# A change to a kernel

A Trainium2 kernel in raw Bass. Each change is traced through the code before it is run; then its result is given, and at the end why.

## The inputs

From the reference program:

~~~python
kernel_name = 'mk_flamingo_gated_d2_seqx_r8_be4e16'
~~~

The reference program's inputs, by name, type and shape:

~~~text
x: float32 [4, 512, 128]
ctx_1024: float32 [4, 77, 128]
mask_SxS2_ik0: int32 [512, 77]
g_xattn: float32 [2]
g_ffn: float32 [2]
L0_xattn_Wq: float32 [128, 128]
L0_xattn_Wkv: float32 [128, 256]
L0_xattn_Wo: float32 [128, 128]
L0_xattn_bo: float32 [128]
L0_ffn_Wr: float32 [128, 8]
L0_ffn_br: float32 [8]
L0_ffn_W1: float32 [8, 128, 256]
L0_ffn_b1: float32 [8, 256]
L0_ffn_W2: float32 [8, 256, 128]
L0_ffn_b2: float32 [8, 128]
L1_xattn_Wq: float32 [128, 128]
L1_xattn_bq: float32 [128]
L1_xattn_Wk: float32 [128, 128]
L1_xattn_bk: float32 [128]
L1_xattn_Wv: float32 [128, 128]
L1_xattn_bv: float32 [128]
L1_xattn_Wo: float32 [128, 128]
L1_xattn_bo: float32 [128]
L1_ffn_w_gate: float32 [8, 128]
L1_ffn_w_gate_proj: float32 [8, 256, 128]
L1_ffn_w_up_proj: float32 [8, 256, 128]
L1_ffn_w_down_proj: float32 [8, 128, 256]
~~~

## The kernel

This version passes the check below. Parts that the changes do not touch are left out, as marked.

~~~python
from contextlib import ExitStack
import concourse.bass as bass
from concourse import mybir
F32 = mybir.dt.float32
F32R = mybir.dt.float32r
BF16 = mybir.dt.bfloat16
I32 = mybir.dt.int32
ALU = mybir.AluOpType
ACT = mybir.ActivationFunctionType
AX = mybir.AxisListType
P = 128
D = 128
LAYERS = 2
NB, SEQ, KEYS = 4, 512, 77
TPB = SEQ // P
NT = NB * TPB
TOKENS = NB * SEQ
HEADS, HD = 16, 8
GROUPS, HPG = 4, 4
GK = HPG * KEYS
KT = 3
KROWS = 103
KSIZE = [min(KROWS, GK - KROWS * j) for j in range(KT)]
NS = KT * GROUPS
SCALE = float(HD) ** -0.5
EPS = 1e-5
E, HID = 8, 256
HC = HID // P
MASKED = -1e30
CLAMP = 1e25
SLOTS = 8
ROWS = 14
SHORT = 4
LAG_UP, LAG_DOWN, LAG_OUT = 1, 3, 4
CHOICES = [1, 2]
PARTS = 4
PART_NB = 2
PART_TOKENS = PART_NB * SEQ
TILES = [(PART_TOKENS * CHOICES[p // 2] + E * (P - 1)) // P for p in range(PARTS)]
FIRST = [sum(TILES[:p]) for p in range(PARTS)]
REGION = PART_TOKENS + P
BLOCKS = REGION // P
EXPERT_BLOCKS = PART_TOKENS // P
DUMMY = E * BLOCKS
FILL_AT = [9, 12]
PAY = D + 2
ROW = [D, PAY]
FW = [2 * HID + D + HC, 3 * HID]
NOROW = 1 << 20
C_ID, C_COS, C_SIN = 0, P, P + SEQ
C_HM = C_SIN + SEQ
C_HMV = C_HM + HPG
C_U = C_HMV + KT * 32
C_DESC = C_U + P
C_EB = C_DESC + E
C_K128 = C_EB + E
C_LT = C_K128 + EXPERT_BLOCKS
C_J = C_LT + E * E
C_END = C_J + max(TILES)
C_FRONT = P
W_Q, W_QR, W_K, W_KR, W_V, W_O, W_BV, W_BO = [D * i for i in range(8)]
W_R = 8 * D
W_BR = W_R + E
W_BQ = W_BR + E
W_BK = W_BQ + 1
W_END = W_BK + 1
SCORE_BANKS, RING = 2, 3
AUG_KEY = 32
AT = {
    "gather": 0, "results": 0, "stats": -26, "normalise": -25, "bias": 9, "maxima": -12, "turn": -22, "project": -20, "high": -19, "low": -19,
    "split": -3, "augment": -2, "weigh0": 5, "weigh1": 9, "weigh2": 13, "sums": 13, "den": 15, "widen": 15, "rden": 17,
    "output": 18, "stats2": 19, "normalise2": 23, "turn2": 23, "router": 25, "route_exp": 26, "ranks": 28,
    "plan": 30, "scatter0": 29, "scatter1": 31, "scatter2": 34, "scatter3": 35,
}
PLANNED = {"ranks": 27, "plan": 28}
PLANNED_LATER = {"ranks": 27, "plan": 28, "scatter0": 28, "scatter1": 29, "scatter2": 30, "scatter3": 31}
TAIL = {
    "den": 14, "widen": 14, "rden": 16, "output": 17, "stats2": 18, "normalise2": 20, "turn2": 20, "router": 22, "route_exp": 23,
    "ranks": 24, "plan": 25, "scatter0": 25, "scatter1": 25, "scatter2": 26, "scatter3": 26,
}
LAST = NS * (NB - 1)
SECOND = 95
RETURNED_FRONT = [
    {"gather": 70, "results": 77, "stats": 77, "normalise": 78, "turn": 79, "project": 80, "high": 81, "low": 81, "maxima": 85,
     "split": 93, "augment": 93},
    {"gather": 73, "results": 82, "stats": 82, "normalise": 83, "turn": 85, "project": 87, "high": 88, "low": 88},
    {"gather": 90, "results": 99, "stats": 99, "normalise": 101, "turn": 102, "project": 103, "high": 104, "low": 104},
    {"gather": 93, "results": 104},
]
UNITS = [1, 2, 2, 2, 1, 2, 2, 2, 1, 1]
UNITS_ALONE = [2] * 8
UNITS_SECOND = [2, 2, 2, 3, 2, 3, 2]
OPENING = {
    0: {"stats": -26, "normalise": -25, "turn": -22, "project": -20, "high": -19, "low": -18, "spread": -17},
    1: {"stats": -20, "normalise": -17, "turn": -15, "project": -2, "high": -1, "low": 0, "maxima": 3},
}
K_COPIES, Q_COPIES = (6, 4), (1, 0)
TILE_AT = [51, 70, SECOND + 51, SECOND + 77]
WEIGHTS_AHEAD, ROWS_AHEAD = 5, 7
FIRST_ROWS = [-1, -1, -1, -5]
RETURN_AT = TILE_AT[2] + TILES[2] + LAG_OUT + 4
END = TILE_AT[3] + TILES[3] + LAG_OUT
STEPS = range(AT["stats"], END + 2 * NB + 1)
KEYS_AT = [-21, LAST + 12]
KEYS_SPREAD_AT = [-20, LAST + 14]
VALUES_AT = [[-1, 0, 1], [LAST + 26, LAST + 28, LAST + 30]]
BLOCKS_BY_ACT_AT = [-19, LAST + 25]
BLOCKS_BY_DVE_AT = [-19, LAST + 27]
SET_UP_AT = -1
MASK_AT = 2
AUG_AT = -10
def at_step(n, stage):
    l, b = divmod(n, NB)
    if l and stage in RETURNED_FRONT[b]:
        return RETURNED_FRONT[b][stage]
    if n in OPENING and stage in OPENING[n]:
        return OPENING[n][stage]
    if l == 0 and stage.startswith("scatter"):
        return at_step(b // PART_NB * PART_NB + PART_NB - 1, "plan") + 1 + 2 * (b % PART_NB) + int(stage[-1]) // 2
    if b == PART_NB - 1 and stage in (PLANNED if n < NB else PLANNED_LATER):
        return SECOND * l + NS * b + (PLANNED if n < NB else PLANNED_LATER)[stage]
    if stage == "spread":
        return None
    return SECOND * l + NS * b + (TAIL[stage] if b == NB - 1 and stage in TAIL else AT[stage])
def due(stage, k):
    return [n for n in range(LAYERS * NB) if at_step(n, stage) == k]
def score_tiles(k):
    return [(NB * l + (k - SECOND * l) // NS, (k - SECOND * l) % NS) for l in range(LAYERS) if 0 <= k - SECOND * l < NB * NS]
def max_units(k):
    found = []
    for n in range(LAYERS * NB):
        units = UNITS_ALONE if n == NB else UNITS_SECOND if n == 1 else UNITS
        i = k - at_step(n, "maxima")
        if 0 <= i < len(units):
            found += [(n, sum(units[:i]) + u) for u in range(units[i])]
    return found
def part_of(n):
    return n // PART_NB
def plans(k):
    return [p for p in range(PARTS) if at_step(PART_NB * p + PART_NB - 1, "plan") == k]
def tile_steps(k):
    return [(p, k - TILE_AT[p]) for p in range(PARTS) if 0 <= k - TILE_AT[p] <= TILES[p] - 1 + LAG_OUT]
def layer_of(j):
    return int(j >= FIRST[2])
def bcast(ap, axis, n):
    ap = ap.unsqueeze(axis)
    shape = list(ap.shape)
    shape[axis] = n
    return ap.broadcast_to(shape)
def two_layers(nc, x_in, ctx_in, ctxk_in, mask_in, gates_in, w0_in, w1_in, f0_in, f1_in, const_in, aug_in, ids_in, pad_in, out):
    w_in, f_in = [w0_in, w1_in], [f0_in, f1_in]
    with ExitStack() as ctx:
        def sb(name, shape, dt=F32):
            return ctx.enter_context(nc.sbuf_tensor(name, shape, dt))
        def pb(name):
            return ctx.enter_context(nc.psum_tensor(name, [P, 512], F32))
        def sem(name):
            return ctx.enter_context(nc.semaphore(name))
        routed = [nc.dram_tensor(f"routed{p}", ((DUMMY + 1 if p // 2 else TILES[p]) * P, ROW[p // 2]), F32, kind="Internal").ap() for p in range(PARTS)]
        expert_out = nc.dram_tensor("expert_out", (CHOICES[1] * TOKENS, D), F32, kind="Internal").ap()
        x = sb("x", [P, NT, D])
        cst = sb("cst", [P, C_END])
        ident = cst[:, C_ID:C_ID + P]
        cos, sin = cst[:, C_COS:C_COS + SEQ], cst[:, C_SIN:C_SIN + SEQ]
        hm = cst[:, C_HM:C_HM + HPG]
        hmv = cst[:, C_HMV:C_HMV + KT * 32].rearrange("p (j c) -> p j c", j=KT)
        desc, ebase = cst[:, C_DESC:C_DESC + E], cst[:, C_EB:C_EB + E]
        probs = sb("probs", [P, NS, SEQ])
        fw = sb("fw", [P, SLOTS, max(FW)])
        spare = probs[:, :, :].rearrange("p s c -> p (s c)")
        augf = spare[:, 0:GROUPS * GK]
        aug = sb("aug", [P, GROUPS, GK], F32R)
        ids = sb("ids", [P, 2, NT], I32)
        pad = sb("pad", [P, PAY])
        cx4 = sb("cx4", [P, NB, HPG, KEYS])
        select = sb("select", [P, GROUPS, 10, 32], F32R)
        maski = sb("maski", [P, TPB, KEYS], I32)
        gates = sb("gates", [P, 4])
        tg = sb("tg", [P, 4])
        w = [sb(f"w{l}", [P, W_END]) for l in range(LAYERS)]
        prefix16 = sb("prefix16", [P, P], BF16)
        ones16 = sb("ones16", [P, P], BF16)
        half = sb("half", [P, TPB])
        kr1 = sb("kr1", [P, NB * KEYS])
        khl = [sb(f"khl{i}", [P, NB * KEYS], F32R) for i in range(2)]
        ksp = spare[:, GROUPS * GK:2 * GROUPS * GK]
        ks = sb("ks", [P, GROUPS, NB, GK], F32R)
        ks_by_head = ks[:, :, :, :].rearrange("p g b c -> p (g b) c")
        vb = sb("vb", [P, KT, NB, D])
        tgbo = [sb(f"tgbo{l}", [P, D]) for l in range(LAYERS)]
        st = sb("st", [P, TPB, 6])
        mv = sb("mv", [P, TPB, 2])
        ve = sb("ve", [P, TPB])
        rstd = sb("rstd", [P, TPB])
        nrm = sb("nrm", [P, TPB, D])
        nT = sb("nT", [P, SEQ])
        qr1 = sb("qr1", [P, SEQ])
        qr2 = sb("qr2", [P, SEQ])
        qhl = [[sb(f"qhl{h}_{i}", [P, SEQ], F32R) for i in range(2)] for h in range(2)]
        qs = [sb(f"qs{i}", [P, GROUPS, SEQ], F32R) for i in range(3)]
        negm = sb("negm", [P, TPB, HEADS])
        negmh = sb("negmh", [P, TPB, HEADS], F32R)
        augt = [sb(f"augt{l}", [P, TPB, P]) for l in range(LAYERS)]
        augT = [sb(f"augT{i}", [P, SEQ], F32R) for i in range(2)]
        maskT = sb("maskT", [P, SEQ], F32R)
        nums = sb("nums", [P, SEQ])
        dens = sb("dens", [P, SEQ])
        rd = sb("rd", [P, TPB, HEADS])
        rdx = dens
        att = sb("att", [P, SEQ])
        st2 = sb("st2", [P, TPB, 6])
        mv2 = sb("mv2", [P, TPB, 2])
        ve2 = sb("ve2", [P, TPB])
        rstd2 = sb("rstd2", [P, TPB])
        pay = [sb(f"pay{c}", [P, 2 * TPB, PAY]) for c in range(2)]
        nT2 = sb("nT2", [P, SEQ])
        lg = sb("lg", [P, TPB, E])
        lg2 = sb("lg2", [P, TPB, E])
        wt = sb("wt", [P, TPB, E])
        wm = sb("wm", [P, TPB])
        mx = [sb(f"mx{i}", [P, TPB]) for i in range(2)]
        oh = [sb(f"oh{i}", [P, TPB, E], BF16) for i in range(2)]
        ohs = sb("ohs", [P, TPB, E], BF16)
        chosen = sb("chosen", [P, PART_NB, TPB, E], BF16)
        place = sb("place", [P, PART_NB, TPB])
        first_row = sb("first_row", [P, E])
        moved = sb("moved", [P, PART_NB * TPB, E])
        offset = sb("offset", [P, PART_NB * TPB])
        run = [sb(f"run{p}", [P, PART_NB + 1, E], BF16) for p in range(PARTS)]
        tally = sb("tally", [P, E])
        shifted = sb("shifted", [P, TPB, E])
        expd = sb("expd", [P, TPB, E])
        se = sb("se", [P, TPB])
        re = sb("re", [P, TPB])
        rk = sb("rk", [P, TPB, E])
        ginv = sb("ginv", [P, TPB])
        slotf = sb("slotf", [P, TPB])
        slot = [sb(f"slot{c}", [P, NT], I32) for c in range(2)]
        gt = sb("gt", [P, E, EXPERT_BLOCKS])
        tiles = sb("tiles", [P, E])
        cumx = sb("cumx", [P, E, E])
        cum = sb("cum", [P, E])
        le = sb("le", [P, max(TILES), E])
        let = sb("let", [P, max(TILES), E])
# ... lines 245 to 264 left out
        turn_bank = [ps_n, ps_d]
        vtmp = [yin[0], [probs[:, NS // 2 + j, :] for j in range(KT)]]
        kr2, cxk = yin[0][2][:, 0:NB * KEYS], yin[0][3][:, 0:NB * KEYS]
        ld_x = [sem(f"ld_x{b}") for b in range(NB)]
# ... lines 269 to 293 left out
        pay2_ok = sem("pay2_ok")
        sh_ok, ex_ok, ohs_ok, slot_ok, scattered = sem("sh_ok"), sem("ex_ok"), sem("ohs_ok"), sem("slot_ok"), [sem(f"scattered{n}") for n in range(LAYERS * NB)]
        meta_ok = sem("meta_ok")
        s_dve, s_act, s_pool = sem("s_dve"), sem("s_act"), sem("s_pool")
# ... lines 298 to 300 left out
        f_put = [sem(f"f_put{i}") for i in range(ROWS)]
        y_ld = [[[sem(f"y_ld{l}_{b}_{c}") for c in range(CHOICES[l])] for b in range(NB)] for l in range(LAYERS)]
        x_ok, o_put = sem("x_ok"), sem("o_put")
        block = ctx.enter_context(nc.Block())
        def pay_rows(n):
            return slice((n % 2) * TPB, (n % 2 + 1) * TPB)
        def pay_of(n):
            return pay[0 if n >= NB else part_of(n)]
        def by_dma(n):
            return len(range(n % 3 or 3, n + 1, 3))
        opening_bank = [ps_s[0], ps_s[1], ps_n, ps_d]
        def score_tile(s):
            return s // GROUPS, s % GROUPS
        class Count:
            def __init__(self, n=0):
                self.n = n
            def next(self):
                self.n += 1
                return self.n - 1
        def turn_step(p, t):
            return sum(TILES[q] + LAG_DOWN for q in range(p)) + t
        def loaded(j):
            before = range(j % ROWS, j, ROWS)
            return r_ld[j % ROWS], 16 * (1 + sum(1 if layer_of(m) else 2 for m in before))
        def returned(j):
            if layer_of(j):
                return f_put[j % ROWS], 16 * len([m for m in range(j % ROWS, j + 1, ROWS) if layer_of(m)])
            return r_ld[j % ROWS], 32 * len(range(j % ROWS, j + 1, ROWS))
        def last_tiles(p):
            return range(FIRST[p] + TILES[p] - ROWS, FIRST[p] + TILES[p])
        def weights_of(j):
            return fw[:, j % SLOTS, :]
        def rows_of(j):
            return xt[:, j % ROWS, :]
        def return_at(b):
            return RETURN_AT + 3 * b if b < PART_NB else END + b
        @block.sync
        def _(sp):
            sp.dma_start(x[:, 0:TPB, :], x_in[:, 0:TPB, :]).then_inc(ld_x[0], 16)
            sp.dma_start(cst[:, 0:C_FRONT], const_in[:, 0:C_FRONT]).then_inc(ld_id, 16)
            sp.dma_start(cxk[:, :], ctxk_in).then_inc(ld_k, 16)
            sp.dma_start(w[0][:, 0:W_V], w_in[0][:, 0:W_V]).then_inc(ld_qk, 16)
            sp.dma_start(cst[:, C_FRONT:C_END], const_in[:, C_FRONT:C_END]).then_inc(ld_c, 16)
            sp.dma_start(x[:, TPB:2 * TPB, :], x_in[:, TPB:2 * TPB, :]).then_inc(ld_x[1], 16)
            sp.dma_start(w[0][:, W_V:W_END], w_in[0][:, W_V:W_END]).then_inc(ld_w[0], 16)
            sp.dma_start(augf, aug_in).then_inc(ld_aug, 16)
            sp.dma_start(cx4[:, :, :, :], ctx_in).then_inc(ld_kv, 16)
            sp.dma_start(maski[:, :, :], mask_in).then_inc(ld_m, 16)
            for b in range(2, NB):
                sp.dma_start(x[:, b * TPB:(b + 1) * TPB, :], x_in[:, b * TPB:(b + 1) * TPB, :]).then_inc(ld_x[b], 16)
            sp.dma_start(ids[:, :, :], ids_in).then_inc(ld_i, 16)
            sp.dma_start(pad[:, :], pad_in).then_inc(ld_pad, 16)
            def spread_q(n):
                if n >= 3:
                    sp.wait_ge(sc_full, NS * (n - 2))
                for g in range(GROUPS):
                    for half, ready in enumerate((qh_ok, ql_ok)):
                        if g == 0:
                            sp.wait_ge(ready, n + 1)
                        for c in range(2):
                            rows = 64 * c + 32 * half
                            sp.dma_start(qs[n % 3][rows:rows + 32, g, :].bitcast(F32), qhl[half][n % 2][32 * g:32 * g + 32, :].bitcast(F32)).then_inc(qspread[n % 3][g], 16)
            def dummy_rows():
                sp.wait_ge(ld_pad, 16)
                for p in range(PARTS // 2, PARTS):
                    sp.dma_start(routed[p][DUMMY * P:(DUMMY + 1) * P, :], pad[:, :]).then_inc(padded[p], 16)
            def pad_rows(p):
                sp.wait_ge(pad_ok, p - PARTS // 2 + 1)
                _, offsets = nc.values_load_multi_w_load_instructions(
                    pad_at[p][0:1, :], engines=(mybir.EngineType.SP,), min_val=0, max_val=(DUMMY - 1) * P * PAY,
                    skip_runtime_bounds_check_because="no expert has more rows than a part has tokens")
                for e in range(E):
                    at = offsets[e]
                    sp.dma_start(routed[p].rearrange("k c -> (k c)")[bass.ds(at, P * PAY)].rearrange("(p c) -> p c", p=P), pad[:, :]).then_inc(padded[p], 16)
            weights_at, rows_from = [{}, {}, {}, {}], [{}, {}, {}, {}]
            def offsets(p, row, t, count, last):
                _, values = nc.values_load_multi_w_load_instructions(
                    meta[p][0:1, row, t:t + count], engines=(mybir.EngineType.SP,), min_val=0, max_val=last,
                    skip_runtime_bounds_check_because="plan clamps it")
                return {t + i: v for i, v in enumerate(values)}
            def load_weights(p, t):
                l, j = p // 2, FIRST[p] + t
                if t == 0:
                    sp.wait_ge(meta_ok, p + 1)
                    if p == 0:
                        for q in range(PARTS // 2):
                            sp.wait_ge(filled[q], 16)
                if t % SLOTS == 0:
                    weights_at[p].update(offsets(p, 0, t, min(SLOTS, TILES[p] - t), (E - 1) * P * FW[l]))
                if j >= SLOTS:
                    sp.wait_ge(f_y, j - SLOTS + 1)
                sp.dma_start(weights_of(j)[:, 0:FW[l]], f_in[l].rearrange("e p f -> (e p f)")[bass.ds(weights_at[p][t], P * FW[l])].rearrange("(p f) -> p f", p=P)).then_inc(w_ld[j % SLOTS], 16)
            def load_rows(p, t):
                j = FIRST[p] + t
                if p // 2 and t % SLOTS == 0:
                    rows_from[p].update(offsets(p, 1, t, min(SLOTS, TILES[p] - t), DUMMY * P * PAY))
                if t == 0:
                    for n in range(PART_NB * p, PART_NB * (p + 1)):
                        sp.wait_ge(scattered[n], 16 * TPB * CHOICES[p // 2])
                    if p // 2:
                        sp.wait_ge(padded[p], 16 * (E + 1))
                if j >= ROWS:
                    sp.wait_ge(*returned(j - ROWS))
                sp.dma_start(rows_of(j)[:, 0:ROW[p // 2]], tile_rows(p, t)).then_inc(r_ld[j % ROWS], 16)
            def tile_rows(p, t):
                if p // 2 == 0:
                    return routed[p][t * P:(t + 1) * P, :]
                size = P * PAY
                return routed[p].rearrange("k c -> (k c)")[bass.ds(rows_from[p][t], size)].rearrange("(p c) -> p c", p=P)
            def keep_tile(p, t):
                j = FIRST[p] + t
                sp.wait_ge(f_y, j + 1)
                sp.dma_start(tile_rows(p, t), rows_of(j)[:, 0:D]).then_inc(r_ld[j % ROWS], 16)
            def load_results(b):
                p = part_of(NB + b)
                if b % PART_NB == 0:
                    for j in last_tiles(p):
                        sp.wait_ge(*returned(j))
                    sp.wait_ge(pv_ok, KT * NB * LAYERS)
                for c in range(CHOICES[1]):
                    src = expert_out[c * TOKENS + b * SEQ:c * TOKENS + (b + 1) * SEQ, :].rearrange("(t p) d -> p t d", p=P)
                    if not c:
                        sp.wait_ge(x_ok, b + 1)
                    sp.dma_start(yin[c][b].rearrange("p (t c) -> p t c", c=D), src).then_inc(y_ld[1][b][c], 16)
            def store(b):
                sp.wait_ge(x_ok, NB + b + 1)
                sp.dma_start(out[:, b * TPB:(b + 1) * TPB, :], x[:, b * TPB:(b + 1) * TPB, :]).then_inc(o_put, 16)
            for k in STEPS:
                for p in plans(k):
                    if p // 2:
                        pad_rows(p)
                for b in range(NB):
                    if k == return_at(b):
                        load_results(b)
                    if k == return_at(b) + 5:
                        store(b)
                for p in range(PARTS):
                    planned = at_step(PART_NB * p + PART_NB - 1, "plan")
                    if p < 2 and LAG_OUT <= k - TILE_AT[p] < TILES[p] + LAG_OUT:
                        keep_tile(p, k - TILE_AT[p] - LAG_OUT)
                    for t in range(TILES[p]):
                        if k == max(planned, TILE_AT[p] + t - WEIGHTS_AHEAD):
                            load_weights(p, t)
                    for t in range(TILES[p]):
                        if k == TILE_AT[p] + max(FIRST_ROWS[p], t - ROWS_AHEAD):
                            load_rows(p, t)
                for n in due("low", k):
                    if n:
                        spread_q(n)
                    if n == 1:
                        sp.dma_start(w[1][:, :], w_in[1]).then_inc(ld_w[1], 16)
                        dummy_rows()
            sp.wait_ge(o_put, 16 * NB)
        @block.gpsimd
        def _(pool):
            chain = Count()
            def link(ins):
                ins.then_inc(s_pool, 1)
                pool.wait_ge(s_pool, chain.next() + 1)
            nc.gpsimd.memset(select[:, :, :, :].bitcast(F32), 0.0).then_inc(s_select, 1)
            nc.gpsimd.memset(half[:, :], -0.5)
            nc.gpsimd.memset(ones16[:, :], 1.0)
            for l in range(LAYERS):
                nc.gpsimd.memset(augt[l][:, :, :], 0.0)
            for p in range(PARTS):
                last = nc.gpsimd.memset(run[p][:, 0, :], 0.0)
            last.then_inc(s_const, 1)
            def power(var, ve_, rstd_, done, n):
                pool.wait_ge(var, n + 1)
                link(nc.gpsimd.tensor_scalar(ve_[:, :], (mv if var is var1 else mv2)[:, :, 1], EPS, None, ALU.add))
                nc.gpsimd.tensor_tensor(rstd_[:, :], ve_[:, :], half[:, :], ALU.pow).then_inc(done, 1)
            def add_q(n):
                pool.wait_ge(rot_ok, n + 1)
                if n:
                    pool.wait_ge(ql_ok, n)
                nc.gpsimd.tensor_tensor(qr1[:, :], qr1[:, :], qr2[:, :], ALU.add).then_inc(q_ok, 1)
            def add_bias(n):
                l, b = divmod(n, NB)
                pool.wait_ge(s_tgbo, l + 1)
                pool.wait_ge(nrm_ok, n + 1)
                xb = x[:, b * TPB:(b + 1) * TPB, :]
                nc.gpsimd.tensor_tensor(xb, xb, bcast(tgbo[l][:, :], 1, TPB), ALU.add).then_inc(xb_ok, 1)
            def scatter(n, i):
                l, b = divmod(n, NB)
                if i == 0:
                    pool.wait_ge(slot_ok, PARTS // 2 + n - NB + 1 if l else part_of(n) + 1)
                    if l == 0:
                        pool.wait_ge(filled[part_of(n)], 16)
                    if l:
                        pool.wait_ge(pay2_ok, n - NB + 1)
                for c in range(CHOICES[l]):
                    t = b * TPB + i
                    pool.indirect_dma_start(
                        out=routed[part_of(n)], out_offset=bass.IndirectOffsetOnAxis(ap=slot[c][:, t:t + 1], axis=0),
                        in_=(pay[c] if l else pay_of(n))[:, (b % 2) * TPB + i, 0:ROW[l]], in_offset=None).then_inc(scattered[n], 16)
            def second_copy(n):
                at = pay_rows(n)
                pool.wait_ge(nrm2_ok, n + 1)
                pool.wait_ge(scattered[n - 2], 16 * TPB * CHOICES[(n - 2) // NB])
                nc.gpsimd.tensor_copy(pay[1][:, at, 0:D], pay[0][:, at, 0:D]).then_inc(pay2_ok, 1)
            last_row = pool.alloc_register("last_row")
            pool.reg_mov(last_row, CHOICES[1] * TOKENS - 1)
            def put_tile(p, t):
                j = FIRST[p] + t
                pool.wait_ge(f_y, j + 1)
                pool.indirect_dma_start(
                    out=expert_out, out_offset=bass.IndirectOffsetOnAxis(ap=rows_of(j)[:, D:D + 1].bitcast(I32), axis=0),
                    in_=rows_of(j)[:, 0:D], in_offset=None, bounds_check=last_row, oob_is_err=False).then_inc(f_put[j % ROWS], 16)
            def gather(b):
                p = part_of(b)
                if b % PART_NB == 0:
                    for j in last_tiles(p):
                        pool.wait_ge(*returned(j))
                if b == 0:
                    pool.wait_ge(s_vb, KT)
                for i in range(TPB):
                    t = b * TPB + i
                    pool.indirect_dma_start(
                        out=yin[0][b][:, i * D:(i + 1) * D], out_offset=None,
                        in_=routed[p], in_offset=bass.IndirectOffsetOnAxis(ap=slot[0][:, t:t + 1], axis=0)).then_inc(y_ld[0][b][0], 16)
            for k in STEPS:
                for n in due("project", k):
                    if n < NB:
                        add_q(n)
                for n in due("stats", k):
                    power(var1, ve, rstd, rstd1_ok, n)
                    if n == 0:
                        nc.gpsimd.memset(zeros, 0.0).then_inc(s_zero, 1)
                for n in due("bias", k):
                    add_bias(n)
                for n in due("stats2", k):
                    power(var2, ve2, rstd2, rstd2_ok, n)
                for n in due("normalise2", k):
                    if n >= NB:
                        second_copy(n)
                for i in range(TPB):
                    for n in due(f"scatter{i}", k):
                        scatter(n, i)
                for n in due("gather", k):
                    if n >= NB:
                        gather(n - NB)
                for p, t in tile_steps(k):
                    if p >= 2 and t >= LAG_OUT:
                        put_tile(p, t - LAG_OUT)
        @block.scalar
        def _(act):
            act.dma_start(gates[:, :], gates_in).then_inc(ld_g, 16)
            act.wait_ge(ld_g, 16)
            nc.scalar.activation(tg[:, :], gates[:, :], ACT.Tanh).then_inc(s_tanh, 1)
            act.wait_ge(s_select, 1)
            act.wait_ge(ld_id, 16)
            for pair in (select[:, :, 6:8, :], select[:, :, 1:4:2, :]):
                nc.scalar.activation(pair, bcast(ident.rearrange("p (g r) -> p g r", g=GROUPS), 2, 2), ACT.Copy).then_inc(s_select, 1)
            def copy_nT(n):
                act.wait_ge(nrmT_ok, n + 1)
                nc.scalar.activation(nT[:, :], ps_t[:, :], ACT.Copy).then_inc(nT_ok, 1)
            def high_q(n):
                act.wait_ge(q_ok, n + 1)
                if n >= 3:
                    for g in range(GROUPS):
                        act.wait_ge(qspread[(n - 2) % 3][g], 64 * by_dma(n - 2))
                nc.scalar.activation(qhl[0][n % 2][:, :], qr1[:, :], ACT.Copy).then_inc(qh_ok, 1)
            def take_q():
                for g in range(GROUPS):
                    act.wait_ge(q_turn, g + 1)
                    nc.scalar.activation(qs[0][:, g, :], opening_bank[g][:, :], ACT.Copy).then_inc(q_taken, 1)
            def copy_augT(n):
                act.wait_ge(augt_tr, n + 1)
                if n >= 2:
                    act.wait_ge(sc_full, NS * (n - 1))
                nc.scalar.activation(augT[n % 2][:, :], ps_t[:, :], ACT.Copy).then_inc(augT_ok, 1)
            def exps(n, s):
                j, g = score_tile(s)
                act.wait_ge(sc_full, NS * n + s + 1)
                if n and g == 0:
                    act.wait_ge(pv_ok, KT * (n - 1) + j + 1)
                nc.scalar.activation(probs[0:KSIZE[j], s, :], ps_s[(NS * n + s) % SCORE_BANKS][0:KSIZE[j], :], ACT.Exp, scale=SCALE).then_inc(exp_ok, 1)
            def copy_nd(n):
                act.wait_ge(pv_ok, KT * (n + 1))
                if n:
                    act.wait_ge(att_ok, n)
                nc.scalar.activation(dens[:, :], ps_d[:, :], ACT.Copy).then_inc(nd_ok, 1)
                nc.scalar.activation(nums[:, :], ps_n[:, :], ACT.Copy).then_inc(nd_ok, 1)
            def widen_rd(n):
                act.wait_ge(rd_ok, n + 1)
                if n:
                    act.wait_ge(rd_tr, n)
                nc.scalar.activation(rdx[:, :].rearrange("p (q d) -> p q d", d=HD),
                                     bcast(rd[:, :, :].rearrange("p t h -> p (t h)"), 2, HD), ACT.Copy).then_inc(rdx_ok, 1)
            def copy_nT2(n):
                act.wait_ge(pay_tr, n + 1)
                nc.scalar.activation(nT2[:, :], ps_t[:, :], ACT.Copy).then_inc(nT2_ok, 1)
            def route_exp(n):
                act.wait_ge(sh_ok, n + 1)
                if n < NB:
                    nc.scalar.activation(expd[:, :, :], shifted[:, :, :], ACT.Exp).then_inc(ex_ok, 1)
                else:
                    nc.scalar.activation(se[:, :], shifted[:, :, 0], ACT.Exp).then_inc(ex_ok, 1)
            def take_keys():
                for g in range(GROUPS):
                    act.wait_ge(k_full, g + 1)
                    nc.scalar.activation(ksp[:, g * NB * KEYS:(g + 1) * NB * KEYS], opening_bank[g][:, 0:NB * KEYS], ACT.Copy).then_inc(k_even, 1)
            def mask_keys(l):
                act.wait_ge(k_even, GROUPS)
                act.wait_ge(k_odd, GROUPS * l)
                if l:
                    act.wait_ge(sc_full, NS * NB * l)
                for h in range(HPG // 2):
                    last = nc.scalar.activation(ks_by_head[:, :, h * KEYS:(h + 1) * KEYS], ksp.rearrange("p (q k) -> p q k", k=KEYS),
                                                ACT.Copy, scale=hm[:, h:h + 1])
                last.then_inc(ks_ok, 1)
            def relu(j):
                act.wait_ge(f_up, j + 1)
                for c in range(HC):
                    last = nc.scalar.activation(hid[j % 2][:, c, :], up_bank[j % 2][:, c * P:(c + 1) * P], ACT.Relu,
                                                bias=weights_of(j)[:, FW[0] - HC + c:FW[0] - HC + c + 1])
                last.then_inc(f_hid, 1)
            def tanh(j):
                act.wait_ge(f_up, j + 1)
                nc.scalar.activation(tanhs[j % 2], up_bank[j % 2][:, 0:HID], ACT.Tanh, scale=0.5).then_inc(f_th, 1)
            def read_turned(p, t):
                j, d = FIRST[p] + t, FIRST[p] + t - LAG_DOWN
                bank = turn_bank[t % 2]
                act.wait_ge(f_bank, turn_step(p, t) + 1)
                if t < TILES[p]:
                    nc.scalar.activation(xT[j % 2][:, :], bank[:, 0:P], ACT.Copy).then_inc(f_xT, 1)
                if t >= LAG_DOWN:
                    nc.scalar.activation(rows_of(d)[:, 0:D], bank[:, P:P + D], ACT.Copy, scale=rows_of(d)[:, D + 1:D + 2]).then_inc(f_y, 1)
            def fill_rows(p):
                act.wait_ge(s_zero, 1)
                act.dma_start(routed[p].rearrange("(k p) c -> p k c", p=P), bcast(zeros, 1, TILES[p])).then_inc(filled[p], 16)
            for k in STEPS:
                for n, s in score_tiles(k):
                    exps(n, s)
                for p in range(PARTS // 2):
                    if k == FILL_AT[p]:
                        fill_rows(p)
                if k == MASK_AT:
# ... lines 639 to 651 left out
                for n in due("sums", k):
                    copy_nd(n)
                for n in due("widen", k):
                    widen_rd(n)
                for n in due("turn2", k):
                    copy_nT2(n)
                for n in due("route_exp", k):
                    route_exp(n)
                for l in range(LAYERS):
                    if k == KEYS_SPREAD_AT[l] and l == 0:
                        take_keys()
                    if k == BLOCKS_BY_ACT_AT[l]:
                        mask_keys(l)
                for p, t in tile_steps(k):
                    if p >= 2 and t < TILES[p] + LAG_DOWN:
                        read_turned(p, t)
                    if LAG_UP <= t < TILES[p] + LAG_UP:
                        (tanh if p >= 2 else relu)(FIRST[p] + t - LAG_UP)
        @block.tensor
        def _(pe):
            unit = Count()
            reader = []
            def ring():
                u = unit.next()
                if u >= RING:
                    pe.wait_ge(ring_used, u - RING + 1)
                return ps_a[u % RING]
            def keys(l):
                pe.wait_ge(ld_w[l] if l else ld_qk, 16)
                pe.wait_ge(ld_k, 16)
                for c in ((W_K,) if l else (W_K, W_KR)):
                    nc.tensor.matmul(ring()[:, 0:NB * KEYS], w[l][:, c:c + D], cxk[:, :], start=True, stop=True).then_inc(ring_full, 1)
            def copies(at, c, g):
                return select[:, g, at[c]:at[c] + 4, :].rearrange("p b r -> p (b r)")
            def spread_keys(l):
                pe.wait_ge(k_split, l + 1)
                if l == 0:
                    pe.wait_ge(s_select, 3)
                for g in range(GROUPS):
                    bank = (ring() if l else opening_bank[g])[:, 0:NB * KEYS]
                    for c in range(2):
                        last = nc.tensor.matmul(bank, copies(K_COPIES, c, g), khl[c][:, :], start=c == 0, stop=c == 1)
                    last.then_inc(ring_full if l else k_full, 1)
            def spread_q():
                pe.wait_ge(k_even, GROUPS)
                pe.wait_ge(qh_ok, 1)
                pe.wait_ge(ql_ok, 1)
                for g in range(GROUPS):
                    for c in range(2):
                        last = nc.tensor.matmul(opening_bank[g][:, :], copies(Q_COPIES, c, g), qhl[c][0][:, :], start=c == 0, stop=c == 1)
                    last.then_inc(q_turn, 1)
            def values(l, j):
                if l == 0 and j == 0:
                    pe.wait_ge(ld_w[0], 16)
                    pe.wait_ge(ld_kv, 16)
                    pe.wait_ge(ld_c, 16)
                bank = ring()
                for b in range(NB):
                    src = cx4[:, b, :, :].rearrange("p h k -> p (h k)")[:, KROWS * j:KROWS * j + KSIZE[j]]
                    last = nc.tensor.matmul(bank[0:KSIZE[j], b * D:(b + 1) * D], src, w[l][:, W_V:W_V + D], start=True, stop=True)
                last.then_inc(ring_full, 1)
            def transposes(src, done, read, value):
                if reader:
                    pe.wait_ge(*reader[-1])
                reader.append((read, value))
                for i in range(TPB):
                    last = nc.tensor.transpose(ps_t[:, i * P:(i + 1) * P], src(i), ident)
                last.then_inc(done, 1)
            def project(n):
                pe.wait_ge(nT_ok, n + 1)
                for c in ((W_Q, W_QR) if n < NB else (W_Q,)):
                    nc.tensor.matmul(ring()[:, :], w[n // NB][:, c:c + D], nT[:, :], start=True, stop=True).then_inc(ring_full, 1)
            def front(n):
                pe.wait_ge(nrm_ok, n + 1)
                transposes(lambda i: nrm[:, i, :], nrmT_ok, nT_ok, n + 1)
            def scores_for_max(n, u):
                l, b = divmod(n, NB)
                g, i = divmod(u, TPB)
                if u == 0 and b == 0:
                    pe.wait_ge(ks_ok, 2 * (l + 1))
                if i == 0 and n == 0:
                    pe.wait_ge(q_taken, g + 1)
                elif i == 0:
                    pe.wait_ge(qspread[n % 3][g], 64 * by_dma(n))
                bank = ring()
                if l:
                    if n == NB and u == 0:
                        pe.wait_ge(maskT_ok, 1)
                    nc.tensor.matmul(bank[:, 0:GK], maskT[:, i * P:(i + 1) * P], aug[:, g, :], start=True, stop=False)
                nc.tensor.matmul(bank[:, 0:GK], qs[n % 3][:, g, i * P:(i + 1) * P], ks[:, g, b, :], start=not l, stop=True).then_inc(ring_full, 1)
            def augmenting(n):
                pe.wait_ge(augt_ok, n + 1)
                transposes(lambda i: augt[n // NB][:, i, :], augt_tr, augT_ok, n + 1)
            def scores(n, s):
                l, b = divmod(n, NB)
                j, g = score_tile(s)
                k = NS * n + s
                if s == 0:
                    pe.wait_ge(augT_ok, n + 1)
# ... lines 751 to 758 left out
            def weigh(n, j):
                l, b = divmod(n, NB)
                pe.wait_ge(exp_ok, NS * n + GROUPS * (j + 1))
                if j == 0:
                    if b == 0:
# ... lines 764 to 774 left out
            def den_to_tokens(n):
                pe.wait_ge(nd_ok, 2 * n + 1)
                transposes(lambda i: dens[:, i * P:(i + 1) * P], den_tr, rd_ok, n + 1)
            def rden_to_dims(n):
                pe.wait_ge(rdx_ok, n + 1)
                transposes(lambda i: rdx[:, i * P:(i + 1) * P], rd_tr, att_ok, n + 1)
            def output(n):
                pe.wait_ge(att_ok, n + 1)
                bank = ring()
                for i in range(TPB):
                    last = nc.tensor.matmul(bank[:, i * D:(i + 1) * D], att[:, i * P:(i + 1) * P], w[n // NB][:, W_O:W_O + D], start=True, stop=True)
                last.then_inc(ring_full, 1)
            def routed_T(n):
                pe.wait_ge(nrm2_ok, n + 1)
                transposes(lambda i: pay_of(n)[:, (n % 2) * TPB + i, 0:D], pay_tr, nT2_ok, n + 1)
            def router(n):
                pe.wait_ge(nT2_ok, n + 1)
                bank = ring()
                for i in range(TPB):
                    last = nc.tensor.matmul(bank[:, i * E:(i + 1) * E], nT2[:, i * P:(i + 1) * P], w[n // NB][:, W_R:W_R + E], start=True, stop=True)
                last.then_inc(ring_full, 1)
            def ranks(n):
                l, b = divmod(n, NB)
                pe.wait_ge(ohs_ok, n + 1)
                if n == 0:
                    pe.wait_ge(s_const, 1)
                bank = ring()
                nc.tensor.matmul(bank[:, 0:TPB * E], prefix16[:, :], ohs[:, :, :].rearrange("p t e -> p (t e)"), start=True, stop=False)
                for i in range(1, TPB):
                    nc.tensor.matmul(bank[:, i * E:TPB * E], ones16[:, :], ohs[:, 0:TPB - i, :].rearrange("p t e -> p (t e)"), start=False, stop=False)
                if n % PART_NB:
                    pe.wait_ge(run_ok, n)
                nc.tensor.matmul(bank[:, 0:TPB * E], ones16[:, :], bcast(run[part_of(n)][:, n % PART_NB, :], 1, TPB), start=False, stop=True).then_inc(ring_full, 1)
            def totals(p):
                pe.wait_ge(run_ok, PART_NB * (p + 1))
                nc.tensor.matmul(ring()[:, 0:E], ones16[:, :], run[p][:, PART_NB, :], start=True, stop=True).then_inc(ring_full, 1)
            def turn_and_down(p, t):
                l, j, d = p // 2, FIRST[p] + t, FIRST[p] + t - LAG_DOWN
                bank = turn_bank[t % 2]
                if t == 0 and p % 2 == 0:
                    pe.wait_ge(exp_ok, NS * NB * (l + 1))
                    pe.wait_ge(nd_ok, 2 * NB * (l + 1))
                read = FIRST[p] + max(0, t - 1 - LAG_DOWN)
# ... lines 818 to 830 left out
            def up(p, j):
                pe.wait_ge(f_xT, j + 1)
                pe.wait_ge(w_ld[j % SLOTS], 16 * (j // SLOTS + 1))
                for c in range(2 * HC if p >= 2 else HC):
                    last = nc.tensor.matmul(up_bank[j % 2][:, c * P:(c + 1) * P], weights_of(j)[:, c * P:(c + 1) * P], xT[j % 2][:, :], start=True, stop=True)
                last.then_inc(f_up, 1)
            pe.wait_ge(ld_id, 16)
            for k in STEPS:
                for n, s in score_tiles(k):
                    scores(n, s)
                for n, u in max_units(k):
                    scores_for_max(n, u)
                for n in due("den", k):
                    den_to_tokens(n)
                for n in due("rden", k):
                    rden_to_dims(n)
                for n in due("router", k):
                    router(n)
                for n in due("ranks", k):
                    ranks(n)
                for p in plans(k):
                    totals(p)
                for n in due("project", k):
                    project(n)
                for n in due("output", k):
                    output(n)
                for l in range(LAYERS):
                    if k == KEYS_AT[l]:
# ... lines 859 to 871 left out
                for n in due("augment", k):
                    augmenting(n)
                for n in due("turn2", k):
                    routed_T(n)
                for j in range(KT):
# ... lines 877 to 884 left out
        def _(dve):
            unit, chain = Count(), Count()
            def link(ins):
                ins.then_inc(s_dve, 1)
                dve.wait_ge(s_dve, chain.next() + 1)
            def ring():
                u = unit.next()
                dve.wait_ge(ring_full, u + 1)
                return ps_a[u % RING]
# ... lines 894 to 926 left out
            def take_keys(l):
                dve.wait_ge(pv_ok, KT * NB * l)
                for g in range(GROUPS):
                    bank = ring()
                    nc.vector.tensor_copy(ksp[:, g * NB * KEYS:(g + 1) * NB * KEYS], bank[:, 0:NB * KEYS]).then_inc(k_odd, 1)
                    dve.wait_ge(k_odd, g + 1)
                    dve.sem_inc(ring_used, 1)
            def mask_keys(l):
                dve.wait_ge(k_even, GROUPS)
                dve.wait_ge(k_odd, GROUPS * l)
                if l:
                    dve.wait_ge(sc_full, NS * NB * l)
                for h in range(HPG // 2, HPG):
                    last = nc.vector.tensor_scalar(ks_by_head[:, :, h * KEYS:(h + 1) * KEYS], ksp.rearrange("p (q k) -> p q k", k=KEYS),
                                                   hm[:, h:h + 1], None, ALU.mult)
                last.then_inc(ks_ok, 1)
            def set_up():
                dve.wait_ge(ld_c, 16)
                nc.vector.tensor_copy(prefix16[:, :], cst[:, C_U:C_U + P])
                dve.wait_ge(ld_m, 16)
                dve.wait_ge(s_const, 1)
                nc.vector.tensor_scalar(augt[1][:, :, AUG_KEY:AUG_KEY + KEYS], maski[:, :, :], 0.0, MASKED, ALU.is_equal, ALU.mult).then_inc(s_masked, 1)
            def statistics(src, st_, mv_, done):
                for i in range(TPB):
                    last = nc.vector.bn_stats(st_[:, i, :], src[:, i, :])
                link(last)
                for i in range(TPB):
                    last = nc.vector.bn_aggr(mv_[:, i, :], st_[:, i, :])
                last.then_inc(done, 1)
            def normalise(src, dst, mv_, rstd_, done):
                for i in range(TPB):
                    last = nc.vector.tensor_scalar(dst(i), src[:, i, :], mv_[:, i, 0:1], rstd_[:, i:i + 1], ALU.subtract, ALU.mult)
                last.then_inc(done, 1)
            def xs(n):
                b = n % NB
                return x[:, b * TPB:(b + 1) * TPB, :]
            def front_stats(n):
                if n < NB:
                    dve.wait_ge(ld_x[n], 16)
                if n:
                    dve.wait_ge(rstd1_ok, n)
                statistics(xs(n), st, mv, var1)
            def front_normalise(n):
                dve.wait_ge(rstd1_ok, n + 1)
                dve.wait_ge(var1, n + 1)
                if n:
                    dve.wait_ge(nrmT_ok, n)
                normalise(xs(n), lambda i: nrm[:, i, :], mv, rstd, nrm_ok)
# ... lines 975 to 989 left out
            def low_q(n):
                dve.wait_ge(qh_ok, n + 1)
                dve.wait_ge(q_ok, n + 1)
                nc.vector.tensor_tensor(qhl[1][n % 2][:, :], qr1[:, :], qhl[0][n % 2][:, :].bitcast(F32), ALU.subtract).then_inc(ql_ok, 1)
            def maxima(n, u):
                g, i = divmod(u, TPB)
                a = ring()
                nc.vector.tensor_reduce(negm[:, i, g * HPG:(g + 1) * HPG], a[:, 0:GK].rearrange("p (h k) -> p h k", h=HPG),
                                        AX.X, ALU.max, negate=True).then_inc(ring_used, 1)
# ... lines 999 to 1011 left out
            def recip_den(n):
                dve.wait_ge(den_tr, n + 1)
                if n:
                    dve.wait_ge(rdx_ok, n)
                link(nc.vector.tensor_scalar(rd[:, :, :], ps_t[:, :].rearrange("p (t h d) -> p t h d", t=TPB, d=HD)[:, :, :, 0], 1e-30, None, ALU.max))
                nc.vector.reciprocal(rd[:, :, :], rd[:, :, :]).then_inc(rd_ok, 1)
            def weigh_out(n):
                dve.wait_ge(rd_tr, n + 1)
                dve.wait_ge(nd_ok, 2 * n + 2)
                nc.vector.tensor_tensor(att[:, :], ps_t[:, :], nums[:, :], ALU.mult).then_inc(att_ok, 1)
            def residual(n):
                l = n // NB
                a = ring()
                dve.wait_ge(xb_ok, n + 1)
                nc.vector.scalar_tensor_tensor(xs(n).rearrange("p t c -> p (t c)"), a[:, :], tg[:, 2 * l:2 * l + 1],
                                               xs(n).rearrange("p t c -> p (t c)"), ALU.mult, ALU.add).then_inc(ring_used, 1)
                dve.wait_ge(ring_used, unit.n)
            def normalise2(n):
                dve.wait_ge(rstd2_ok, n + 1)
                dve.wait_ge(var2, n + 1)
                if n >= NB:
                    m = n - NB if n < NB + 2 else n - 2
                    dve.wait_ge(scattered[m], 16 * TPB * CHOICES[m // NB])
                normalise(xs(n), lambda i: pay_of(n)[:, (n % 2) * TPB + i, 0:D], mv2, rstd2, nrm2_ok)
            def best(src, m, one_hot):
                link(nc.vector.tensor_reduce(m[:, :], src[:, :, :], AX.X, ALU.max))
                link(nc.vector.tensor_tensor(wt[:, :, :], src[:, :, :], bcast(m[:, :], 2, E), ALU.is_equal))
                link(nc.vector.tensor_tensor(wt[:, :, :], wt[:, :, :], bcast(desc, 1, TPB), ALU.mult))
                link(nc.vector.tensor_reduce(wm[:, :], wt[:, :, :], AX.X, ALU.max))
                link(nc.vector.tensor_tensor(one_hot[:, :, :], wt[:, :, :], bcast(wm[:, :], 2, E), ALU.is_equal))
# ... lines 1042 to 1063 left out
            def label(n):
                l, b = divmod(n, NB)
                if n == NB:
                    dve.wait_ge(ld_i, 16)
                for c in range(CHOICES[l]):
                    nc.vector.tensor_copy(pay[c][:, pay_rows(n), D].bitcast(I32), ids[:, c, b * TPB:(b + 1) * TPB])
            def gate_and_slots(n):
# ... lines 1071 to 1086 left out
                nc.vector.reciprocal(ginv[:, :], (re if l else se)[:, :])
                for c in range(CHOICES[l]):
                    last = nc.vector.tensor_tensor(picked[c][:, :, :], rk[:, :, :], oh[c][:, :, :] if l else chosen[:, b % PART_NB, :, :], ALU.mult)
                link(last)
                nc.vector.tensor_scalar(gcol[0], ginv[:, :], scale, 0.5 if l else 1.0, ALU.mult, ALU.mult)
                for c in range(CHOICES[l]):
                    last = nc.vector.tensor_reduce(row[c][:, :], picked[c][:, :, :], AX.X, ALU.add)
                link(last)
                if l == 0:
                    return
                nc.vector.tensor_tensor(gcol[1], gcol[0], se[:, :], ALU.mult)
                for c in range(CHOICES[l]):
                    last = nc.vector.tensor_copy(slot[c][:, now], row[c][:, :])
                last.then_inc(slot_ok, 1)
            def close_ranks(p):
                link(nc.vector.tensor_tensor(first_row[:, :], cum[:, :], tiles[:, :], ALU.subtract))
                link(nc.vector.tensor_scalar(first_row[:, :], first_row[:, :], float(P), None, ALU.mult))
                link(nc.vector.tensor_tensor(moved[:, :, :], chosen[:, :, :, :].rearrange("p b t e -> p (b t) e"), bcast(first_row[:, :], 1, PART_NB * TPB), ALU.mult))
                link(nc.vector.tensor_reduce(offset[:, :], moved[:, :, :], AX.X, ALU.add))
                at = slice(p * PART_NB * TPB, (p + 1) * PART_NB * TPB)
                nc.vector.tensor_tensor(slot[0][:, at], offset[:, :], place[:, :, :].rearrange("p b t -> p (b t)"), ALU.add).then_inc(slot_ok, 1)
            def plan(p):
                l, nt = p // 2, TILES[p]
                a = ring()
# ... lines 1111 to 1133 left out
            def hidden(j):
                dve.wait_ge(f_th, j - FIRST[2] + 1)
                bank = up_bank[j % 2]
                nc.vector.scalar_tensor_tensor(silu[j % 2], tanhs[j % 2], 1.0, bank[:, 0:HID], ALU.add, ALU.mult).then_inc(f_silu, 1)
                dve.wait_ge(f_silu, j - FIRST[2] + 1)
                nc.vector.tensor_tensor(hid[j % 2][:, :, :].rearrange("p c t -> p (c t)"), silu[j % 2], bank[:, HID:2 * HID], ALU.mult).then_inc(f_hid, 1)
            def read_turned(p, t):
                j, d = FIRST[p] + t, FIRST[p] + t - LAG_DOWN
                bank = turn_bank[t % 2]
                dve.wait_ge(f_bank, turn_step(p, t) + 1)
                if t < TILES[p]:
                    nc.vector.tensor_copy(xT[j % 2][:, :], bank[:, 0:P]).then_inc(f_xT, 1)
                if t >= LAG_DOWN:
                    nc.vector.tensor_tensor(rows_of(d)[:, 0:D], bank[:, P:P + D], weights_of(d)[:, 2 * HID:2 * HID + D], ALU.add).then_inc(f_y, 1)
            def add_results(l, b):
                if l == 0:
                    dve.wait_ge(y_ld[0][b][0], 16 * TPB)
                    for i in range(TPB):
                        t = b * TPB + i
# ... lines 1153 to 1155 left out
                dst = xs(b).rearrange("p t c -> p (t c)")
                for c in range(CHOICES[l]):
                    dve.wait_ge(y_ld[l][b][c], 16)
                    last = nc.vector.tensor_tensor(dst, dst, yin[c][b], ALU.add)
                    if c < CHOICES[l] - 1:
                        link(last)
                last.then_inc(x_ok, 1)
            for k in STEPS:
                for n, u in max_units(k):
                    maxima(n, u)
                for n in due("den", k):
                    recip_den(n)
                for n in due("rden", k):
                    weigh_out(n)
                for n in due("router", k):
                    choose(n)
                for n in due("ranks", k):
                    gate_and_slots(n)
                for p in plans(k):
                    plan(p)
                for n in due("project", k):
                    rotate(n)
                for n in due("low", k):
                    low_q(n)
                for n in due("output", k):
                    residual(n)
                for l in range(LAYERS):
                    if k == KEYS_AT[l]:
# ... lines 1184 to 1187 left out
                        keys(l)
                    if l and k == KEYS_SPREAD_AT[l]:
                        take_keys(l)
                    for j in range(KT):
# ... lines 1192 to 1197 left out
                for n in due("split", k):
                    split_max(n)
                for n in due("stats2", k):
                    statistics(xs(n), st2, mv2, var2)
                for n in due("results", k):
# ... lines 1203 to 1207 left out
                for n in due("normalise", k):
                    front_normalise(n)
                for n in due("normalise2", k):
                    normalise2(n)
                    if n >= NB:
                        label(n)
                for p, t in tile_steps(k):
                    if p < 2 and t < TILES[p] + LAG_DOWN:
                        read_turned(p, t)
                    if p >= 2 and LAG_UP <= t < TILES[p] + LAG_UP:
                        hidden(FIRST[p] + t - LAG_UP)
                for b in range(NB):
# ... lines 1220 to 1253 left out
def kernel(**a):
# ... lines 1255 to 1262 left out
    def attention(wq, wk, wv, wo, bq, bk, bv, bo, wr, br):
        return np.ascontiguousarray(np.concatenate(
            [wq, wq[:, half_turned], wk, wk[:, half_turned], wv, wo, rows(bv), rows(bo), wr, rows(br),
             col(bq), col(bk)], 1))
# ... lines 1267 to 1289 left out
    aps = {k: nc.dram_tensor(k, v.shape, mybir.dt.from_np(v.dtype), kind="ExternalInput").ap() for k, v in arrays.items()}
    out = nc.dram_tensor("out", (P, NT, D), F32, kind="ExternalOutput").ap()
# ... lines 1292 to 1296 left out
~~~

## The check

Each version is built for the chip and then run in the instruction-level simulator with its race detector on. The run must end, and the outputs must be finite and agree with the reference within bounds. A version can fail by a data race, a semaphore race, a deadlock, NaN or inf, wrong values, a read of memory that it has not written, or a refusal by the build. The simulator fills memory that was never written with NaN and refuses most reads of bytes that still belong to an earlier tile. The race detector takes semaphore waits and drains, with what follows from them, as order. Queue order serves between TensorE's matmuls and transposes, except in the row-tile case below; on another engine it does not order a compute instruction's write after an earlier compute instruction's read, whatever the distance. It also counts as data races, when nothing orders them, two engines on one PSUM bank and 32-partition quadrant, reads included; two matmuls from different row tiles of one tiling mode into one bank and quadrant; and two Pool instructions in which different Q7 cores both read or both write the same 16 partitions, the cores being counted from each operand's start partition. A wait on an engine's compute instruction covers its earlier compute instructions. Most reads of SBUF or PSUM bytes last written under another tensor's name are refused, padding included.

## Change 1, to the kernel above

~~~diff
--- before.py
+++ after.py
@@ -42,6 +42,7 @@
 BLOCKS = REGION // P
 EXPERT_BLOCKS = PART_TOKENS // P
 DUMMY = E * BLOCKS
+IN_FLIGHT = 2
 FILL_AT = [9, 12]
 PAY = D + 2
 ROW = [D, PAY]
@@ -458,6 +459,11 @@
                 ins.then_inc(s_pool, 1)
                 pool.wait_ge(s_pool, chain.next() + 1)
             nc.gpsimd.memset(select[:, :, :, :].bitcast(F32), 0.0).then_inc(s_select, 1)
+            flying = []
+            def room(sem_, value):
+                if len(flying) >= IN_FLIGHT:
+                    pool.wait_ge(*flying[-IN_FLIGHT])
+                flying.append((sem_, value))
             nc.gpsimd.memset(half[:, :], -0.5)
             nc.gpsimd.memset(ones16[:, :], 1.0)
             for l in range(LAYERS):
@@ -490,6 +496,7 @@
                         pool.wait_ge(pay2_ok, n - NB + 1)
                 for c in range(CHOICES[l]):
                     t = b * TPB + i
+                    room(scattered[n], 16 * (i * CHOICES[l] + c + 1))
                     pool.indirect_dma_start(
                         out=routed[part_of(n)], out_offset=bass.IndirectOffsetOnAxis(ap=slot[c][:, t:t + 1], axis=0),
                         in_=(pay[c] if l else pay_of(n))[:, (b % 2) * TPB + i, 0:ROW[l]], in_offset=None).then_inc(scattered[n], 16)
@@ -503,6 +510,7 @@
             def put_tile(p, t):
                 j = FIRST[p] + t
                 pool.wait_ge(f_y, j + 1)
+                room(*returned(j))
                 pool.indirect_dma_start(
                     out=expert_out, out_offset=bass.IndirectOffsetOnAxis(ap=rows_of(j)[:, D:D + 1].bitcast(I32), axis=0),
                     in_=rows_of(j)[:, 0:D], in_offset=None, bounds_check=last_row, oob_is_err=False).then_inc(f_put[j % ROWS], 16)
@@ -515,6 +523,7 @@
                     pool.wait_ge(s_vb, KT)
                 for i in range(TPB):
                     t = b * TPB + i
+                    room(y_ld[0][b][0], 16 * (i + 1))
                     pool.indirect_dma_start(
                         out=yin[0][b][:, i * D:(i + 1) * D], out_offset=None,
                         in_=routed[p], in_offset=bass.IndirectOffsetOnAxis(ap=slot[0][:, t:t + 1], axis=0)).then_inc(y_ld[0][b][0], 16)
~~~

### Trace

1. Hunks in order.
   - Hunk 1 adds the constant `IN_FLIGHT = 2`.
   - Hunk 2 adds the list `flying` and `room(sem_, value)`. From the third call on, this emits `pool.wait_ge(*flying[-IN_FLIGHT])` on the Pool queue, then records the new DMA's semaphore and target.
   - Hunk 3 calls `room(scattered[n], 16 * (i * CHOICES[l] + c + 1))` before each scatter.
   - Hunk 4 calls `room(*returned(j))` before each `put_tile` DMA, on `f_put[j % ROWS]`.
   - Hunk 5 calls `room(y_ld[0][b][0], 16 * (i + 1))` before each gather DMA.
   - No buffer, bank, shape or operand changes.

2. Sizes. `TILES` is (1024 + 1016)//128 = 15 twice, then (2048 + 1016)//128 = 23 twice. `FIRST` is 0, 15, 30, 53. The plan for part 0 falls at step 12 + 28 = 40, so scatters of n=0 come at 41, 41, 42, 42 and those of n=1 at 43, 43, 44, 44.

3. Bookkeeping: does `flying[-2]` name the DMA two back? With A and B recorded, a third call reads A, then appends C. A fourth reads B. `flying` is filled while the Pool program is traced in issue order, and the steps loop emits calls in that same order. The index is right.

4. Could the new waits hang? Each target belongs to a DMA already issued on the Pool queue before the wait, and every smaller increment of that semaphore comes from earlier DMAs too. For `scattered[n]` in layer 0 the values are 16, 32, 48, 64. In layer 1, with two choices, they run 16 to 128, matching the total `16 * TPB * CHOICES`. Nothing later on Pool is needed, so no cycle forms.

5. `put_tile`: j=30 gives `f_put[2]`, m in {2, 16, 30}, of which only 30 is in layer 1, so 16. j=44 gives the same semaphore at 32. Can puts 30 and 44 be in flight together? `load_rows` for 44 first does `sp.wait_ge(*returned(j - ROWS))`, which is f_put[2] >= 16, and put 44 waits on `f_y`, which follows that load. One DMA per semaphore is in flight, so these entries have a single producer. The last, j=75, uses f_put[5] in the same way. Closed.

6. Scatter, first trips. n=0, i=0: list empty, no wait, DMA 0 issued with `.then_inc(scattered[n], 16)`. i=1: length 1, no wait, DMA 1 issued on the same `scattered[0]`. i=2: `pool.wait_ge(scattered[0], 16)`, with DMAs 0 and 1 both possibly in flight. Can anything but DMA 0 lift the count to 16? Between the two issues there is no wait at all: the one-time waits sit under `if i == 0`. DMA 1 contributes its own 16 to the same counter.

7. Does queue order settle it? The Trainium skill's DMA page says otherwise: Pool DMAs run over SDMA engines that finish independently, completion is not FIFO per issuing engine, and two DMAs in flight on one semaphore can let a wait meant for the earlier pass on the later one's increments. It asks for one semaphore per in-flight slot. So `scattered[0] >= 16` can be met by DMA 0, DMA 1 or a mix.

8. Middle and last trips. i=3 waits for 32 with DMA 1 and DMA 2 outstanding, total 48: again short of the total. n=1, i=0 waits for `scattered[0] >= 48` while 64 are coming. In layer 1, n=4 waits for 16 at its third DMA with two outstanding on `scattered[4]`.

9. Gather: b=0, i=2 waits `y_ld[0][0][0] >= 16` with gathers 0 and 1 in flight; the same ambiguity. Its i=0 waits `scattered[3] >= 48`, where 64 are due.

10. Did the original have partial waits of this sort? The printed waits on these semaphores ask for full totals: `16 * TPB * CHOICES[...]` for `scattered`, `16 * TPB` for `y_ld[0]`. With every increment needed, no choice exists there. The partial thresholds come only from this change.

11. Does an ambiguous wait damage data? Consumers keep their full-total waits (`load_rows`, `second_copy`, `normalise2`, printed part of `add_results`), so no bytes lose ordering and values should hold. The fault is purely in which increment meets the wait. Left-out parts of `add_results`, `choose`, `gate_and_slots` and the others do not emit the Pool waits, so they do not alter this.

12. Weighing: deadlock, values and data races are closed by steps 4, 5 and 11. What remains is the third scatter of n=0, where `scattered[0] >= 16` can be met by different increments of two unordered DMAs; it arises on every build, long before the gathers. The forecast is a semaphore race. The residual doubt is whether the detector treats increments from one Pool queue as ordered, which the Trainium skill does not support.

Verdict before the run: it fails with a semaphore race (chance of passing: 13 in 100).

### Result

The version failed with a semaphore race.

~~~text
SemaphoreRace: Pool (I-1265) waits for semaphore $185 scattered0 >= 16, which can be met by Pool (I-1259) (incremented it to 16) and also by Pool (I-1262) (incremented it to 32): on hardware the wait may pass after either.
~~~

## Trying a fix

Step 6 found it: `scattered0 >= 16` is the wait at `i=2`; I-1259 and I-1262, which count to 16 and 32, are DMAs 0 and 1. Steps 8 and 9 list the same slip. Each wait must ask for everything issued on its semaphore; `room` serves all three callers.

~~~diff
--- before.py
+++ after.py
@@ -462,6 +462,9 @@
             flying = []
             def room(sem_, value):
-                if len(flying) >= IN_FLIGHT:
-                    pool.wait_ge(*flying[-IN_FLIGHT])
+                if len(flying) == IN_FLIGHT:
+                    for at, (other, count) in enumerate(flying):
+                        if all(other is not later for later, _ in flying[at + 1:]):
+                            pool.wait_ge(other, count)
+                    flying.clear()
                 flying.append((sem_, value))
             nc.gpsimd.memset(half[:, :], -0.5)
~~~

Before a third DMA, `room` now waits for both outstanding ones, with one wait at the higher target where they share a semaphore. That target equals all increments issued so far, and later ones are issued behind the wait. The cap of two stands. A batch mixing scatters, puts or gathers still holds each semaphore's latest target. The waits need only DMAs already issued, so no deadlock is expected; a second fault hidden by the first is the remaining risk. Chance of passing: 93 in 100.

The patched version passed the check.

The run confirms that waiting for everything issued so far on each semaphore removes the race, and shows no second fault; the patched version was not run on a chip. The patch cures the fault and keeps the cap of two. It gives up the sliding overlap: before a third DMA Pool now waits for both outstanding ones, not only the older. One semaphore per DMA in flight would keep that overlap (not run).

## Why change 1 failed

For a wait for at least a count of DMA increments still in flight, an increment that it does not count is safe only when ordered after the wait or after the increments that it counts. The Trainium skill's DMA page gives the ground: the engines finish independently, and completion is not FIFO per issuing engine. Before the change the printed waits on these scatters asked for the full `16 * TPB * CHOICES[...]`.

On a chip the early pass would loosen only the cap on DMAs in flight: consumers such as `load_rows` still wait for the full count, so the printed code shows no data harm (not run). The ambiguity is real, but nothing the results need rests on it.

The trace in hindsight. Steps 6 and 7 decided it, and the recount agrees: tiles 15, 15, 23, 23; plan at 40; scatters at 41 to 44; layer 1 values 16 to 128.

Step 5 stays incomplete: it clears the `f_put` entries, but in the failing version the wait before the first put reads a scatter's entry. That put falls at step 150, after two scatters each at 148 and 150 for n=6, so it waits `scattered[6] >= 48` with 64 coming (not run). The patched version's `room` serves that call too.

Step 10 rests partly on left-out lines of `add_results`: they decide whether layer 0 also reaches the printed `dve.wait_ge(y_ld[l][b][c], 16)`, which does not ask for the full total of that layer's gathers. Step 12's doubt, whether one Pool queue orders its increments, is settled: the checker does not take it so.

To carry over. When a change throttles DMAs by waiting on an intermediate count of a shared completion semaphore, check whether another DMA already in flight can supply that count; a wait for everything issued on it so far, or one semaphore per DMA in flight, names what has landed.
